# A change to a kernel

A Trainium2 kernel in raw Bass. Each change is traced through the code before it is run; then its result is given, and at the end why.

## The inputs

From the reference program:

~~~python
kernel_name = 'mk_xattn_ffn_d2_seqx_r8_4cc5ed'
~~~

The reference program's inputs, by name, type and shape:

~~~text
x: float32 [32, 128, 128]
ctx_1024: float32 [32, 128, 128]
mask_BxSxS2_ik1: int32 [32, 128, 128]
L0_xattn_Wq: float32 [128, 128]
L0_xattn_Wk: float32 [128, 128]
L0_xattn_Wv: float32 [128, 128]
L0_xattn_Wo: float32 [128, 128]
L0_ffn_W1: float32 [512, 128]
L0_ffn_b1: float32 [512]
L0_ffn_W2: float32 [128, 512]
L0_ffn_b2: float32 [128]
L1_xattn_Wq: float32 [128, 128]
L1_xattn_bq: float32 [128]
L1_xattn_Wk: float32 [32, 128]
L1_xattn_bk: float32 [32]
L1_xattn_Wv: float32 [32, 128]
L1_xattn_bv: float32 [32]
L1_xattn_Wo: float32 [128, 128]
L1_xattn_bo: float32 [128]
L1_xattn_ln_g: float32 [128]
L1_xattn_ln_b: float32 [128]
L1_ffn_wg_red: float32 [16, 128]
L1_ffn_wg: float32 [8, 16]
L1_ffn_w1: float32 [8, 128, 512]
L1_ffn_b1: float32 [8, 512]
L1_ffn_w2: float32 [8, 512, 128]
L1_ffn_b2: float32 [8, 128]
~~~

## The kernel

This version passes the check below. Parts that the changes do not touch are left out, as marked.

~~~python
from contextlib import ExitStack
from functools import partial
import numpy as np
import concourse.bass as bass
from concourse import mybir
ALU = mybir.AluOpType
ACT = mybir.ActivationFunctionType
AX = mybir.AxisListType
F32 = mybir.dt.float32
BF16 = mybir.dt.bfloat16
F16 = mybir.dt.float16
I32 = mybir.dt.int32
B, S, D = 32, 128, 128
HEADS, DK = 16, 8
KV1 = 4
FF = 512
FC = FF // 128
EXPERTS, GATE = 8, 16
QUARTERS = 4
HQ = HEADS // QUARTERS
PAIR = 2 * S
PAIRS = B // 2
BODY = 6
AHEAD = 8
START = -4
EARLY = 8
NB = (B - AHEAD) // BODY
QSLOT = (0, 0, 1, 0, 1, 2)
KSLOT = (0, 1, 0, 2, 1, 0)
SLOTS = len(QSLOT)
FIRST_SLOTS, LAST_SLOTS = (0, 2), (1, 4, 3, 5)
ONES = float(np.uint32(0x3F803F80).view(np.float32))
STRIDE = 8
MAXROW = SLOTS
TILE = 64
VW = DK + 1
VCOL = 32
# ... lines 38 to 44 stand in the diff
LN_EPS = 1e-5
RW = 2 * D + 4
SCORE_AT, TOKEN_AT = 2 * D, 2 * D + 1
TOKENS = B * S
BLOCKS = B + EXPERTS - 1
DUMMIES = BLOCKS - B
REGION = TOKENS + 128
TURNS = 3
SLOTS_OF_P = 3
UNITS = ((0, 6), (6, 12), (12, 18), (18, 22), (22, 26), (26, 28), (28, 30), (30, 32))
UNIT_AT = {end + 3: n for n, (_, end) in enumerate(UNITS)}
SPREAD, HALF_SPREAD = 3, 4
PICKED_AT = {at + (2 if n < SPREAD else 1 if n < HALF_SPREAD else 0): n for at, n in UNIT_AT.items()}
MOST = max(end - lo for lo, end in UNITS)
LAST = B + 6
BIG_ROUND = 12582912.0
def build(nc, a, out):
    ctx = ExitStack()
    with ctx:
        def sb(name, shape, dt=F32):
            return ctx.enter_context(nc.sbuf_tensor(name, shape, dt))
        sems = {}
        def sem(name):
            if name not in sems:
                sems[name] = ctx.enter_context(nc.semaphore(name))
            return sems[name]
        def count(value):
            return max(value, 0) if isinstance(value, int) else value
        SCORE = ctx.enter_context(nc.psum_tensor("score", [128, 2, 512], F32))
        SCORET = ctx.enter_context(nc.psum_tensor("scoreT", [128, 2, 512], F32))
        bank = [SCORE[:, 0, :], SCORE[:, 1, :], SCORET[:, 0, :], SCORET[:, 1, :]]
        bank += [ctx.enter_context(nc.psum_tensor(f"bank{i}", [128, 512], F32)) for i in range(4, 8)]
        PVOUT = bank[4]
        MAXT = bank[7][:, 264:328].bitcast(BF16)
        XNT, VAL = bank[5][:, 0:PAIR], bank[5][:, PAIR:PAIR + D + KV]
        HEADED = bank[4][:, PAIR:PAIR + HEADS * HALF]
        QK = bank[6]
        OUTT, OUTP, OUTX = bank[7][:, 0:128], bank[7][:, 136:264], bank[6][:, 272:408]
        SUMS, FOLD = bank[7][:, 328:330], bank[7][:, 376:512]
        RANKS = bank[7][:, 376:376 + MOST * EXPERTS]
        BASE = bank[6][:, PAIR:PAIR + 2 * EXPERTS]
        XR = sb("XR", [128, B, RW])
        X = XR[:, :, D:2 * D]
        LX = XR[:, :, D - EXPERTS:2 * D]
        LOGITS = XR[:, :, D - EXPERTS:D]
        MASK = XR[:].bitcast(BF16)[:, :, 0:S]
        eye = sb("eye", [128, 128])
        eyeb = sb("eyeb", [128, 128], BF16)
        ones = sb("ones", [128, 128])
        warm = sb("warm", [128, 1])
        negI = sb("negI", [128, 128], BF16)
        upper = sb("upper", [128, 128], BF16)
        cosT = sb("cosT", [128, 128])
        sinT = sb("sinT", [128, 128])
        W0 = sb("W0", [128, 5, 128])
        WV = sb("WV", [128, D + KV])
        W1Q = sb("W1Q", [128, 128])
        W1X = sb("W1X", [128, EXPERTS + 128])
        W1OT = sb("W1OT", [128, 128])
        W1G = sb("W1G", [128, EXPERTS + 128])
        lnb = sb("lnb", [128, 128])
        bob = sb("bob", [128, 128])
        bias1 = sb("bias1", [128, EXPERTS + 128])
        Wcp = sb("Wcp", [128, EXPERTS])
        Wc = sb("Wc", [128, EXPERTS])
        cols = sb("cols", [128, 8])
        rowsb = sb("rowsb", [128, 3, 128])
        F1 = sb("F1", [128, FF])
        F1b = sb("F1b", [128, FC])
        F2 = sb("F2", [128, FC, 128])
        WGR = sb("WGR", [GATE, 128])
        wgr = sb("wgr", [EXPERTS, GATE])
        ME = sb("ME", [128, EXPERTS, FF + FC + D])
        M2 = sb("M2", [128, EXPERTS, FC, 128])
        adj = M2[:].bitcast(I32).rearrange("p e c n -> p (e c) n")
        rank = sb("rank", [128, EXPERTS])
        ctxT = [sb(f"ctxT{i}", [128, PAIR]) for i in range(3)]
        xst = sb("xst", [128, B, 6])
        xmv = sb("xmv", [128, B, 2])
        xrs = sb("xrs", [128, B])
# ... lines 125 to 127 left out
        xsh = sb("xsh", [128, B])
# ... lines 129 to 199 left out
        before = sb("before", [128, 128], F16)
# ... lines 201 to 268 left out
        def body_steps(step, first, end, before=None):
# ... lines 270 to 301 left out
        def _(sp):
# ... lines 303 to 414 left out
            for s in range(BODY):
                lo, end = BODY * s, min(BODY * s + BODY, B)
                sp.wait_ge(sem("mask_made"), end // 2)
                for to, at in ((0, TILE), (TILE, 0)):
                    sp.dma_start(SWAPPED[to:to + TILE, s, 0:end - lo, :], MASK[at:at + TILE, lo:end, :]).then_inc(sem("mask_swapped"), 16)
# ... lines 420 to 446 left out
        def _(pe):
# ... lines 448 to 452 left out
            def attention(L, folds={}):
# ... lines 454 to 461 left out
                        pe.wait_ge(sem("xn_ready"), 2 * (p + P0) + 2)
# ... lines 463 to 470 left out
                        mm.then_inc(sem("xn_transposed"), 1)
# ... lines 472 to 497 left out
                def project_k(k, half):
                    p, b = pair(k), turn(k)
                    if is_pair(p):
# ... lines 501 to 504 left out
                        at = SCORE[:, 0, :] if isinstance(p, int) and p == 0 else QK
                        mm = nc.tensor.matmul(at[:, half * PAIR:(half + 1) * PAIR], W0[:, 2 + half, :], ctxT[b][:],
# ... lines 507 to 527 left out
                def masks_of_scoresT(t):
                    for c in range(2):
                        for r in range(2):
                            at = r ^ c
                            rows_ = (MASK[:, t, :], swapped(t))[c][halves(r), :]
                            nc.tensor.matmul(SCORET[:, r, :].rearrange("p (h q) -> p h q", h=HQ)[:, :, halves(at)], rows_,
# ... lines 534 to 584 left out
                def pv(t, half, k):
# ... lines 586 to 595 left out
                    for r in range(2):
                        c = half * 2 + r
                        for i in range(HQ):
                            at = (packed_head(c, i) if L == 0 else c) * VCOL - r * HALF
                            mm = nc.tensor.matmul(PVOUT[VCOL * i:VCOL * (i + 1), half * 128:(half + 1) * 128],
                                                  Vc[:, k % BODY, at:at + VCOL],
# ... lines 602 to 824 left out
        def _(act):
            act.wait_ge(sem("ones_set"), 1)
            nc.scalar.activation(warm[:], ones[:, 0:1], ACT.Exp).then_inc(sem("warm"), 1)
            def attention(L):
# ... lines 829 to 832 left out
                        act.wait_ge(sem("xn_transposed"), p + P0 + 1)
# ... lines 834 to 863 left out
                def exps(t, half, k):
                    if is_batch(t):
# ... lines 866 to 869 left out
                        at = 2 * p_slot(L, k, half)
                        nc.scalar.activation(P32[:, at:at + 2, :], SCORET[:], ACT.Exp, scale=SCALE).then_inc(sem("exp_done"), 1)
# ... lines 872 to 888 left out
                def normalise(k, tiles):
                    p = pair(k)
                    if is_pair(p):
                        if L == 0:
                            group = next(g for g, (_, end) in enumerate(GROUPS) if 2 * p < end)
                            act.wait_ge(sem("shifted0"), 2 * group + 2)
                        else:
                            act.wait_ge(sem("shifted1"), p + 1)
                        act.wait_ge(sem("xn_transposed"), count(p + P0))
                        for i in tiles:
                            x = X[:, 2 * p + i, :] if isinstance(p, int) else X[:, bass.ds(p * 2 + i, 1), :].rearrange("p o d -> p (o d)")
                            at = slice(2 * p + i, 2 * p + i + 1) if isinstance(p, int) else bass.ds(p * 2 + i, 1)
                            nc.scalar.activation(xn[:, i, :], x, ACT.Identity, bias=xsh[:, at], scale=xrs[:, at]
                                                 ).then_inc(sem("xn_ready"), 1)
                def gate_exp(tile):
                    n = unit_of(tile)
                    at = slice(tile, tile + 1)
                    act.wait_ge(sem("m_shifted"), n + 1)
                    act.wait_ge(sem("logits_centred"), n + 1)
                    nc.scalar.activation(ex[:, tile - UNITS[n][0], :], lg[:, tile - UNITS[n][0], :], ACT.Exp, scale=mrstd[:, at]
                                         ).then_inc(sem("gate_exp"), 1)
                def normalise_out(tile):
                    n = unit_of(tile)
                    at = slice(tile, tile + 1)
                    act.wait_ge(sem("m_shifted"), n + 1)
                    act.wait_ge(sem("logits_centred"), n + 1)
                    nc.scalar.activation(XR[:, tile, 0:D], X[:, tile, :], ACT.Identity, bias=mshift[:, at], scale=mrstd[:, at]
# ... lines 916 to 1035 left out
        def _(pool):
# ... lines 1037 to 1051 left out
            def x_shift(name, tiles, n, index):
                nc.gpsimd.tensor_tensor(xsd[:, tiles], xmv[:, tiles, 1], powers[:, 5:6].broadcast_to([128, n]), ALU.add
                                        ).then_inc(sem(name + "_rstd"), 1)
                pool.wait_ge(sem(name + "_rstd"), 3 * index + 1)
                nc.gpsimd.tensor_tensor(xrs[:, tiles], xsd[:, tiles], powers[:, 0:1].broadcast_to([128, n]), ALU.pow
                                        ).then_inc(sem(name + "_rstd"), 1)
                pool.wait_ge(sem(name + "_rstd"), 3 * index + 2)
                nc.gpsimd.tensor_tensor(xsh[:, tiles], xmv[:, tiles, 0], xrs[:, tiles], ALU.mult).then_inc(sem(name + "_rstd"), 1)
                pool.wait_ge(sem(name + "_rstd"), 3 * index + 3)
                nc.gpsimd.tensor_tensor(xsh[:, tiles], zero[:, 0:n], xsh[:, tiles], ALU.subtract).then_inc(sem(name), 2)
# ... lines 1062 to 1064 left out
            def x_group(g):
                lo, end = GROUPS[g]
                pool.wait_ge(sem("x0_stats"), 2 * end)
                x_shift("shifted0", slice(lo, end), end - lo, g)
            def x_rstd(g):
                lo, end = GROUPS[g]
                tiles, n = slice(lo, end), end - lo
                pool.wait_ge(sem("x0_stats"), 2 * end)
                nc.gpsimd.tensor_tensor(xsd[:, tiles], xmv[:, tiles, 1], powers[:, 5:6].broadcast_to([128, n]), ALU.add
                                        ).then_inc(sem("shifted0_rstd"), 1)
                pool.wait_ge(sem("shifted0_rstd"), 2 * g + 3)
                nc.gpsimd.tensor_tensor(xrs[:, tiles], xsd[:, tiles], powers[:, 0:1].broadcast_to([128, n]), ALU.pow
                                        ).then_inc(sem("shifted0_rstd"), 1)
            def attention(L):
# ... lines 1079 to 1087 left out
                        nc.gpsimd.tensor_tensor(full[which][:], rotA[which], rotB[which], ALU.add).then_inc(sem(f"{nm}_full"), 1)
                def cut(k, which):
                    p = pair(k)
                    if is_pair(p) and not by_vector(p, which):
                        nm = "qk"[which]
                        pc = pieces[turn(k)][:, 3 * which:3 * which + 3, :]
                        h, f, r = pc[:, 0, :], full[which][:], rest[which][:]
                        pool.wait_ge(sem(f"{nm}_high"), p + P0 + 1)
                        nc.gpsimd.tensor_tensor(pc[:, 1, :], f, h, ALU.subtract).then_inc(sem(f"{nm}_pieces"), 1)
                        nc.gpsimd.tensor_tensor(r, f, h, ALU.subtract).then_inc(sem(f"{nm}_pieces"), 1)
                        pool.wait_ge(sem(f"{nm}_pieces"), 3 * (p + P0) + 2)
                        nc.gpsimd.tensor_tensor(pc[:, 2, :], r, pc[:, 1, :], ALU.subtract).then_inc(sem(f"{nm}_pieces"), 1)
                def split_max(t, k):
                    if is_batch(t):
                        nm = negmax[:, k % 2]
                        pool.wait_ge(sem("maxima"), 2 * (t + T0) + 2)
                        pool.wait_ge(sem("negmax_transposed"), count(t + T0))
                        nc.gpsimd.tensor_tensor(negp[:, :, 0, :], nm, zero[:, 0:HEADS].rearrange("p (r h) -> p r h", r=2), ALU.add).then_inc(sem("negmax_split"), 1)
                        pool.wait_ge(sem("negmax_split"), 4 * (t + T0) + 1)
                        nc.gpsimd.tensor_tensor(negrest[:], nm, negp[:, :, 0, :], ALU.subtract).then_inc(sem("negmax_split"), 1)
                        nc.gpsimd.tensor_tensor(negp[:, :, 1, :], nm, negp[:, :, 0, :], ALU.subtract).then_inc(sem("negmax_split"), 1)
                        pool.wait_ge(sem("negmax_split"), 4 * (t + T0) + 3)
                        nc.gpsimd.tensor_tensor(negp[:, :, 2, :], negrest[:], negp[:, :, 1, :], ALU.subtract).then_inc(sem("negmax_split"), 1)
                def out_rstd(u):
                    if is_pair(u):
                        tiles = slice(2 * u % BODY, 2 * u % BODY + 2)
                        pool.wait_ge(sem("out_norm1"), 8 * u + 8)
                        pool.wait_ge(sem("attn_added"), count(2 * u + 2 + B - BODY))
                        nc.gpsimd.tensor_tensor(orstd[:, tiles], omv[:, tiles, 1], powers[:, 5:7], ALU.add).then_inc(sem("out_rstd"), 1)
                        pool.wait_ge(sem("out_rstd"), 2 * u + 1)
                        nc.gpsimd.tensor_tensor(orstd[:, tiles], orstd[:, tiles], powers[:, 0:2], ALU.pow).then_inc(sem("out_rstd"), 1)
                def add_bias(k):
                    p = pair(k)
                    if is_pair(p):
                        pool.wait_ge(sem("xn_ready"), 2 * (p + P0) + 2)
                        pool.wait_ge(sem("base_read"), p + 1)
                        x = LX[:, 2 * p:2 * p + 2, :]
                        nc.gpsimd.tensor_tensor(x, x, bias1[:].unsqueeze(1).broadcast_to([128, 2, EXPERTS + 128]), ALU.add
                                                ).then_inc(sem("x_biased"), 1)
                def own_values(k):
                    p, j = pair(k), k % BODY
                    if is_pair(p):
                        v = Vc[:, j:j + 2, 0:KV1 * VCOL].rearrange("p b (h e) -> p b h e", e=VCOL)[:, :, :, 0:DK]
                        bias = rowsb[:, 0, 0:KV1 * DK].rearrange("p (h d) -> p h d", d=DK).unsqueeze(1).broadcast_to([128, 2, KV1, DK])
                        pool.wait_ge(sem("kv_ready"), B)
                        pool.wait_ge(sem("pv_done"), max(2 * B, 4 * (p + P0) - 8))
                        nc.gpsimd.tensor_tensor(v, KVT[:, 1, 2 * p:2 * p + 2, :].rearrange("p b (h d) -> p b h d", d=DK), bias, ALU.add
                                                ).then_inc(sem("v1_ready"), 1)
                def mean_rstd(n):
                    tiles = slice(*UNITS[n])
                    m = UNITS[n][1] - UNITS[n][0]
                    rs = mrstd[:, tiles]
                    pool.wait_ge(sem("m_aggregated"), UNITS[n][1])
                    nc.gpsimd.tensor_tensor(rs, mmv[:, tiles, 1], powers[:, 5:6].broadcast_to([128, m]), ALU.add).then_inc(sem("m_rstd"), 1)
                    pool.wait_ge(sem("m_rstd"), 2 * n + 1)
                    nc.gpsimd.tensor_tensor(rs, rs, powers[:, 0:1].broadcast_to([128, m]), ALU.pow).then_inc(sem("m_rstd"), 1)
                def scattered_at(t):
                    late = {27: (13, 14), 28: (15, 16), 29: (17, 18), 30: (19, 20), 31: (21, 22), 32: (23, 24, 25), 33: (26, 27), 35: (28, 29),
                            37: (30, 31)}
                    return late.get(t, (t - 14,) if t < 27 else ())
                def scatter(t):
                    if is_batch(t):
                        n = unit_of(t)
                        pool.wait_ge(sem("slots_ready"), n + 1)
                        pool.wait_ge(sem("scored"), n + 1)
                        pool.wait_ge(sem("m_normal"), t + 1)
                        nc.gpsimd.indirect_dma_start(out=rows_d, out_offset=bass.IndirectOffsetOnAxis(ap=sloti[:, t:t + 1], axis=0),
                                                     in_=XR[:, t, :], in_offset=None).then_inc(sem("scattered"), 16)
                def step(t, j):
                    split_max(t + 1, j + 1)
                    if L and j % 2 == 1:
                        out_rstd((t - 3) // 2)
                    elif L:
                        cut(j + 4, 0)
                    elif j % 2 == 0:
                        cut(j + 4, 1)
                    else:
                        cut(j + 5, 0)
                    if L == 0:
                        if j % 2 == 0:
# ... lines 1168 to 1176 stand in the diff
                            add_bias(j + 3)
                        if t in UNIT_AT:
                            mean_rstd(UNIT_AT[t])
                        for i in scattered_at(t):
                            scatter(i)
                return step
            step = attention(0)
            for i in range(2):
                nc.gpsimd.memset(stack[i][:].bitcast(F32)[:, :, 0, :], 0.0).then_inc(sem("stacks_cleared"), 1)
            x_group(0)
            x_group(1)
            for t in range(-AHEAD, START):
                run(step, t)
            early = attention(1)
            def ffn_rstd(p, b):
                if is_pair(p):
                    rstd_of("f_xn_ready", p, 2, fmv[:, b], frstd[:, b], 2)
            def ffn_bias(p):
                if is_pair(p):
                    pool.wait_ge(sem("f_xn_ready"), 2 * p + 2)
                    x = X[:, 2 * p:2 * p + 2, :] if isinstance(p, int) else X[:, bass.ds(p * 2, 2), :]
                    nc.gpsimd.tensor_tensor(x, x, rowsb[:, 2:3, :].broadcast_to([128, 2, 128]), ALU.add).then_inc(sem("f_biased"), 1)
            def fill_rot():
                pool.wait_ge(sem("q_full"), PAIRS)
                pool.wait_ge(sem("k_full"), PAIRS)
                nc.gpsimd.memset(rot[:], ONES).then_inc(sem("rot_filled"), 1)
            def low_keys(n):
                at = slice(n * 512, (n + 1) * 512)
                pool.wait_ge(sem("k1_pieces"), 2 * n + 2)
                nc.gpsimd.tensor_tensor(k1pieces[:, 2, at], k1rest, k1pieces[:, 1, at], ALU.subtract).then_inc(sem("k1_low"), 1)
            def ffn_step(p, b):
                ffn_rstd(p + 4, b)
                ffn_bias(p + 2)
                if p in (4, 5):
                    low_keys(p - 4)
                run_early(early, p)
                if b == 1:
                    pool.wait_ge(sem("x1_stats"), 4 * p + 4)
                    x_shift("shifted1", slice(2 * p - 2, 2 * p + 2), 4, p // 2)
                    x_deviation(slice(2 * p - 2, 2 * p + 2), p // 2)
            def gate_norm():
                pool.wait_ge(sem("gate_unit"), 2)
                nc.gpsimd.tensor_tensor(wgn[:, 1:2], wgn[:, 0:1], powers[0:EXPERTS, 4:5], ALU.pow).then_inc(sem("gate_norm"), 1)
            body_steps(step, START, B + 3, {B - 7: gate_norm,
                                            B - 3: partial(ffn_rstd, 0, 0), B - 2: partial(ffn_rstd, 1, 1),
                                            B - 1: partial(ffn_rstd, 2, 0), B + 1: partial(ffn_rstd, 3, 1)})
            pool.wait_ge(sem("weights_loaded"), LOADED)
            pool.wait_ge(sem("ln_folded"), 3)
            ffn_bias(0)
            ffn_bias(1)
            fill_rot()
            every_pair(ffn_step)
            pool.wait_ge(sem("tokens_numbered"), 1)
            body_steps(early, EARLY - AHEAD, LAST)
            def step(j, r, turn):
                pool.wait_ge(sem("b_y_ready"), count(j + 1))
                pool.sem_inc(sem("going_out"), 1)
                at_ = by[r].bitcast(I32)[:, D:D + 1]
                nc.gpsimd.indirect_dma_start(out=out, out_offset=bass.IndirectOffsetOnAxis(ap=at_, axis=0),
                                             in_=by[r][:, 0:D], in_offset=None).then_inc(sem(f"gone_out{r}"), 16)
            every_block(step, 0, BLOCKS)
            for r in range(TURNS):
                pool.wait_ge(sem(f"gone_out{r}"), 16 * (BLOCKS // TURNS))
        @block.vector
        def _(dve):
            nc.vector.memset(ones[:], 1.0).then_inc(sem("ones_set"), 1)
            nc.vector.memset(XR[:, :, SCORE_AT:RW], 0.0).then_inc(sem("tails_cleared"), 1)
            nc.vector.memset(onesh[:], 1.0).then_inc(sem("ones_set"), 1)
            nc.vector.memset(first[:], 0.0).then_inc(sem("ones_set"), 1)
            nc.vector.memset(negp[:], 0.0).then_inc(sem("ones_set"), 1)
            heads = Vc[:].rearrange("p b (h e) -> p (b h) e", e=VCOL)
            nc.vector.memset(heads[:, :, DK + 1:VCOL], 0.0).then_inc(sem("ones_set"), 1)
            nc.vector.memset(heads[:, :, DK], 1.0).then_inc(sem("ones_set"), 1)
            dve.wait_ge(sem("ones_set"), 6)
            nc.vector.memset(first[0:1, 2, EXPERTS:EXPERTS + 1], -128.0 * B).then_inc(sem("ones_set"), 1)
            dve.wait_ge(sem("ones_set"), 7)
            def norm_stats(name, index, n, src, st_, mv_):
                for i in range(n):
                    nc.vector.bn_stats(st_[:, i, :], src(i)).then_inc(sem(name + "_stats"), 1)
                dve.wait_ge(sem(name + "_stats"), index * 2 * n + n)
# ... lines 1257 to 1264 left out
            def attention(L, folds={}, gaps={}):
# ... lines 1266 to 1272 left out
                def rotate(k, which):
# ... lines 1274 to 1280 left out
                    at = SCORE[:, 0, :] if first_k else QK
                    for tab, dst, off in ((cosT, rotA, 0), (sinT, rotB, PAIR)):
                        ins = nc.vector.tensor_tensor(
                            dst[which].rearrange("p (b s) -> p b s", b=2),
                            at[:, off:off + PAIR].rearrange("p (b s) -> p b s", b=2),
# ... lines 1286 to 1330 left out
                            x = X[:, t, :] if isinstance(t, int) else X[:, bass.ds(t, 1), :].rearrange("p o d -> p (o d)")
                            nc.vector.tensor_tensor(x, x, OUTP, ALU.add).then_inc(sem("attn_added"), 1)
                        else:
                            if k % 2 == 0 and is_pair(pair(k + 8)):
                                dve.wait_ge(sem("q_full"), pair(k + 8) + P0 + 1)
                            dve.wait_ge(sem("x_biased"), pair_of(t, k) + 1)
                            dve.wait_ge(sem("out_rstd"), 2 * (t // 2) + 2)
                            nc.vector.scalar_tensor_tensor(LX[:, t, :], OUTX, orstd[:, k % BODY:k % BODY + 1], LX[:, t, :], ALU.mult, ALU.add
                                                           ).then_inc(sem("attn_added"), 1)
                def base_values(k):
                    p = pair(k)
                    if is_pair(p):
                        tiles = slice(2 * p, 2 * p + 2)
                        dve.wait_ge(sem("q_projected"), p + P0 + 1)
                        dve.wait_ge(sem("q_full"), p + P0 + 1)
                        dve.wait_ge(sem("x_deviated"), p + 1)
                        nc.vector.tensor_tensor(LOGITS[:, tiles, :], BASE.rearrange("p (t e) -> p t e", e=EXPERTS),
                                                xsd[:, tiles].unsqueeze(2).broadcast_to([128, 2, EXPERTS]), ALU.mult).then_inc(sem("base_read"), 1)
                def tile_stats(t):
                    if is_batch(t):
                        dve.wait_ge(sem("attn_added"), t + T0 + 1)
                        nc.vector.bn_stats(mstats[:, t, :], X[:, t, :]).then_inc(sem("m_stats"), 1)
                def aggregate(t):
                    if is_batch(t):
                        dve.wait_ge(sem("m_stats"), t + 1)
                        nc.vector.bn_aggr(mmv[:, t, :], mstats[:, t, :]).then_inc(sem("m_aggregated"), 1)
                def unit(n):
                    lo, end = UNITS[n]
                    return slice(lo, end), end - lo
                def per(n):
                    return [128, unit(n)[1], EXPERTS]
                def ranked(n):
                    return rank[:].unsqueeze(1).broadcast_to(per(n))
                def centre(n):
                    tiles, m = unit(n)
                    dve.wait_ge(sem("attn_added"), UNITS[n][1] + T0)
                    nc.vector.tensor_reduce(top[:, 0, tiles], LOGITS[:, tiles, :], AX.X, ALU.max, negate=True).then_inc(sem("topped"), 1)
                    dve.wait_ge(sem("topped"), 3 * n + 1)
                    nc.vector.tensor_tensor(lg[:, 0:m], LOGITS[:, tiles, :], top[:, 0, tiles].unsqueeze(2).broadcast_to(per(n)), ALU.add
                                            ).then_inc(sem("logits_centred"), 1)
                def best(n):
                    _, m = unit(n)
                    dve.wait_ge(sem("logits_centred"), n + 1)
                    nc.vector.scalar_tensor_tensor(cand[:, 0:m], lg[:, 0:m], 0.0, ranked(n), ALU.is_ge, ALU.mult).then_inc(sem("topped"), 1)
                def pick(n):
                    tiles, m = unit(n)
                    dve.wait_ge(sem("topped"), 3 * n + 2)
                    nc.vector.tensor_reduce(top[:, 1, tiles], cand[:, 0:m], AX.X, ALU.max).then_inc(sem("topped"), 1)
                    dve.wait_ge(sem("topped"), 3 * n + 3)
                    nc.vector.tensor_tensor(chosen[:, 0:m], ranked(n), top[:, 1, tiles].unsqueeze(2).broadcast_to(per(n)), ALU.is_equal
                                            ).then_inc(sem("chosen_ready"), 1)
                def read_ranks(n):
                    _, m = unit(n)
                    dve.wait_ge(sem("ranked"), n + 1)
                    nc.vector.tensor_tensor(product[:, 0:m], RANKS[:, 0:m * EXPERTS].rearrange("p (t e) -> p t e", e=EXPERTS), chosen[:, 0:m],
                                            ALU.mult).then_inc(sem("ranks_read"), 1)
                def count_chosen(n):
                    _, m = unit(n)
                    with nc.allow_low_precision("counts are exact"):
                        nc.vector.tensor_reduce(both[:], chosen[:, 0:m].rearrange("p t e -> p e t"), AX.X, ALU.add).then_inc(sem("summed"), 1)
                def slots_of(n):
                    tiles, m = unit(n)
                    dve.wait_ge(sem("ranks_read"), n + 2)
                    with nc.allow_low_precision("row numbers are exact"):
                        nc.vector.tensor_reduce(sloti[:, tiles], product[:, 0:m], AX.X, ALU.add).then_inc(sem("slots_ready"), 1)
                    dve.wait_ge(sem("summed"), 2 * n + 1)
                    nc.vector.tensor_tensor(sums[:], sums[:], both[:], ALU.add).then_inc(sem("summed"), 1)
                def mean_shift(n):
                    tiles, _ = unit(n)
                    dve.wait_ge(sem("m_rstd"), 2 * n + 2)
                    nc.vector.scalar_tensor_tensor(mshift[:, tiles], mmv[:, tiles, 0], -1.0, mrstd[:, tiles], ALU.mult, ALU.mult
                                                   ).then_inc(sem("m_shifted"), 1)
                def score(n):
                    tiles, m = unit(n)
                    dve.wait_ge(sem("gate_exp"), UNITS[n][1])
                    nc.vector.tensor_reduce(top[:, 2, tiles], ex[:, 0:m], AX.X, ALU.add).then_inc(sem("gate_summed"), 1)
                    dve.wait_ge(sem("gate_summed"), n + 1)
                    nc.vector.reciprocal(XR[:, tiles, SCORE_AT], top[:, 2, tiles]).then_inc(sem("scored"), 1)
                def scored_first(t):
                    return UNIT_AT.get(t - 2) if t > 30 else None
# ... lines 1411 to 1419 stand in the diff
                    else:
                        rotate(j + 5, 1)
                    if isinstance(t, int) and t in gaps:
                        gaps[t]()
                    maxima(t + 2, 1, j + 2)
                    denominators(t - 1)
                    norm_out(t - 1)
                    if isinstance(t, int) and t in folds:
                        dve.wait_ge(sem("out_projected"), t - 1)
                        folds[t]()
                    add_out(t - 2, j - 2)
                def at_front(t):
                    for at, n in UNIT_AT.items():
                        if n < SPREAD:
                            if t == at + 3:
                                read_ranks(n)
                        elif t == at + (2 if n < HALF_SPREAD else 1):
                            read_ranks(n)
                            count_chosen(n)
                            slots_of(n)
                def in_gap(t):
                    for at, n in UNIT_AT.items():
                        if t == at:
                            centre(n)
                        if t == at + (1 if n < HALF_SPREAD else 0):
                            best(n)
                        if t == at + (2 if n < SPREAD else 1 if n < HALF_SPREAD else 0):
                            pick(n)
                        if n < SPREAD and t == at + 3:
                            count_chosen(n)
                        if n < SPREAD and t == at + 4:
                            slots_of(n)
                        if t == at + 1:
                            mean_shift(n)
                def step1(t, j):
                    at_front(t)
                    if scored_first(t) is not None:
                        score(scored_first(t))
                    maxima(t + 2, 0, j + 2)
                    add_out(t - 3, j - 3)
                    aggregate(t - 4)
                    tile_stats(t - 3)
                    if j % 2 == 1:
                        base_values(j + 5)
                    in_gap(t)
                    maxima(t + 2, 1, j + 2)
                    denominators(t - 1)
                    norm_out(t - 1)
                    out_stats(t - 1, j - 1)
                    if scored_last(t) is not None:
                        score(scored_last(t))
                step = (step0, step1)[L]
                return step
            def ffn(early):
                def x_of(p):
                    if isinstance(p, int):
                        return lambda i: X[:, 2 * p + i, :]
                    return lambda i: X[:, bass.ds(p * 2 + i, 1), :].rearrange("p o d -> p (o d)")
                def stats_of(p, b):
                    if is_pair(p):
                        norm_stats("f_xn_ready", p, 2, x_of(p), fstats[:, b], fmv[:, b])
                def normalise(p, b):
                    if is_pair(p):
                        dve.wait_ge(sem("f_transposed"), count(p - 1))
                        norm_apply("f_xn_ready", p, 2, x_of(p), fmv[:, b], frstd[:, b], lambda i: fxn[:, b, i, :])
                def add(p):
                    dve.wait_ge(sem("f_biased"), p + 1)
                    for h in range(2):
                        dve.wait_ge(sem("f_down"), 2 * p + h + 1)
                        x = x_of(p)(h)
                        nc.vector.tensor_tensor(x, x, f_result(p, h), ALU.add).then_inc(sem("f_added"), 1)
                def x_stats(p):
                    dve.wait_ge(sem("f_added"), 2 * p + 2)
                    for t in range(2 * p, 2 * p + 2):
                        nc.vector.bn_stats(xst[:, t, :], X[:, t, :]).then_inc(sem("x1_stats"), 1)
                    dve.wait_ge(sem("x1_stats"), 4 * p + 2)
                    for t in range(2 * p, 2 * p + 2):
                        nc.vector.bn_aggr(xmv[:, t, :], xst[:, t, :]).then_inc(sem("x1_stats"), 1)
                def step(p, b):
                    if p < PAIRS - 1:
# ... lines 1500 to 1510 left out
                def cut_keys(n):
                    at = slice(n * 512, (n + 1) * 512)
                    dve.wait_ge(sem("k1_high"), n + 1)
                    dve.wait_ge(sem("k1_low"), n)
                    for dst in (k1pieces[:, 1, at], k1rest):
                        nc.vector.tensor_tensor(dst, k1full[:, n, :], k1pieces[:, 0, at], ALU.subtract).then_inc(sem("k1_pieces"), 1)
# ... lines 1517 to 1601 left out
            def x_shift(g):
                lo, end = GROUPS[g]
                dve.wait_ge(sem("shifted0_rstd"), 2 * g + 4)
                nc.vector.scalar_tensor_tensor(xsh[:, lo:end], xmv[:, lo:end, 0], -1.0, xrs[:, lo:end], ALU.mult, ALU.mult
                                               ).then_inc(sem("shifted0"), 2)
# ... lines 1607 to 1721 left out
def kernel(**inputs):
# ... lines 1723 to 1725 left out
    g = {k: np.asarray(v) for k, v in inputs.items()}
# ... lines 1727 to 1762 left out
    for name, v in arrays.items():
# ... lines 1764 to 1770 left out
~~~

## The check

Each version is built for the chip and then run in the instruction-level simulator with its race detector on. The run must end, and the outputs must be finite and agree with the reference within bounds. A version can fail by a data race, a semaphore race, a deadlock, NaN or inf, wrong values, a read of memory that it has not written, or a refusal by the build. The simulator fills memory that was never written with NaN and refuses most reads of bytes that still belong to an earlier tile.

## Change 1, to the kernel above

~~~diff
--- before.py
+++ after.py
@@ -38,7 +38,7 @@
 KV = 2 * KV1 * DK
 GROUPS1 = B // 4
 HALF = VCOL // 2
-GROUPS_AT = {2: -2, 3: 3, 4: 6, 5: 9, 6: 12}
+RSTD_AT, SHIFTED_AT = {-2: 2, 3: 3, 6: 4, 9: 5, 12: 6}, {-1: 2, 5: 3, 8: 4, 11: 5, 14: 6}
 GROUPS = ((0, 2), (2, 8), (8, 16), (16, 20), (20, 24), (24, 28), (28, 32))
 SCALE = float(1.0 / np.sqrt(np.float32(DK)))
 MASKED = -float(2.0 ** 100)
@@ -1168,9 +1168,8 @@
                             whole(j + 6, 0)
                         else:
                             whole(j + 5, 1)
-                        for g, at in GROUPS_AT.items():
-                            if t == at:
-                                x_rstd(g)
+                        if t in RSTD_AT:
+                            x_rstd(RSTD_AT[t])
                     if L:
                         if j % 2 == 1:
                             own_values(j + 3)
@@ -1411,9 +1410,8 @@
                 def scored_last(t):
                     return UNIT_AT.get(t - 3) if t <= 28 else None
                 def step0(t, j):
-                    for g, at in GROUPS_AT.items():
-                        if t == at + 1:
-                            x_shift(g)
+                    if t in SHIFTED_AT:
+                        x_shift(SHIFTED_AT[t])
                     maxima(t + 2, 0, j + 2)
                     if j % 2 == 0:
                         rotate(j + 6, 0)
~~~

### Trace

1. Hunks, in order.
   - Constants: `GROUPS_AT` goes. `RSTD_AT` maps step to group as -2:2, 3:3, 6:4, 9:5, 12:6. `SHIFTED_AT` maps -1:2, 5:3, 8:4, 11:5, 14:6.
   - Pool step, L == 0: a dictionary lookup picks `x_rstd(g)`, which touches `xsd`, `xrs`, `x0_stats` and `shifted0_rstd`.
   - Vector `step0`: a lookup picks `x_shift(g)`, which touches `xmv`, `xrs`, `xsh`, `shifted0_rstd` and `shifted0`.

2. Old against new placement. Pool had groups 2..6 at steps -2, 3, 6, 9, 12, and the new map inverts exactly that, so the Pool stream is identical. Vector had `t == at + 1`, giving -1, 4, 7, 10, 13. It now has -1, 5, 8, 11, 14. Group 2 is unchanged and groups 3 to 6 move one Vector step later. Each group still appears once, in ascending order.

3. Is `t` a plain integer for the lookup? `body_steps(step, START, B + 3, ...)` drives layer 0 from -4 to 34, and the same `body_steps` drives `early`. There Pool already evaluates `t in UNIT_AT`, `late.get(t, ...)` and `t < 27`. The steps before START come from Python `range(-AHEAD, START)`. The old `t == at` also had to be true exactly once. Keys -2..14 all lie within -4..34, so every call is emitted.

4. Semaphore values. Pool `x_shift` for groups 0 and 1 makes three increments each on `shifted0_rstd`, reaching 6. `x_rstd(2)` makes the seventh, waits `2 * g + 3` = 7, then the eighth. Vector waits `2 * g + 4` = 8. For group 3 the counts are 9 and 10, with a wait of 10. For group 6 they are 15 and 16, with a wait of 16. Pool alone makes these increments in the printed lines and waits on each producer. If Pool runs ahead, a value above the threshold still means the wanted increment happened.

5. `shifted0`: groups 0 and 1 add 2 each from Pool, reaching 4. Vector adds 2 for group 2 (6), group 3 (8), group 4 (10), group 5 (12) and group 6 (14). ACT's `normalise` waits `2 * group + 2`, for example 8 for group 3 and 14 for group 6. Could Vector's increment of group 2 stand in for Pool's of group 1? Vector waits for `shifted0_rstd` 8, which Pool issues after group 1. That placement is untouched, as group 2 stays at -1.

6. Does the delay close a wait cycle? Vector must reach step 5 without needing `xn` of batch 16 (pair 8). Before that, `rotate(j + 6, 0)` at step 4 takes batch 10, pair 5; at step 5 the `x_shift` call stands ahead of `rotate(j + 5, 1)`, also pair 5. Pair 8 is rotated at step 10. `maxima(t + 2, ...)` at step 4 needs batch 6 only.

7. Could ACT be blocked at an early `normalise` with exps queued behind it that Vector needs? ACT's call site is left out. The schedule starts at `-AHEAD` = -8, so pair 0 first appears with a lead of about 8 steps. Group 2 is published at step -1 for batch 8, a lead of 9. The new leads are 16 - 5 = 11, 20 - 8 = 12, 24 - 11 = 13 and 28 - 14 = 14. With a pipeline lead of 8, ACT reaches batch 16 near step 8, three steps after the shift. Batch 28 comes near step 20, six after. The later groups keep more slack than the unchanged one. No cycle appears in the printed lines.

8. Data hazards from the moved write. `xsh[:, lo:end]` is read by ACT only after `shifted0`. Inputs: `xrs` is ordered by the `shifted0_rstd` wait, and Pool writes only other groups' columns meanwhile (group 4 at step 6 writes 20..24, while group 3 reads 16..20). `xmv` for the group was aggregated before Pool's `x0_stats` wait passed, so the chain through Pool covers it. Layer 1 rewrites `xmv`, `xrs` and `xsh` only after `x1_stats`, which Vector raises in the FFN, after step 14 on its own queue.

9. Same-engine neighbours. At step 5 the shift follows step 4's `add_out(t - 2, ...)` and precedes `maxima(7, 0, ...)`. `xsh` is disjoint from their printed operands, and no read of its output follows on Vector. The operand forms are unchanged.

10. Any remaining use of `GROUPS_AT`? The printed lines have none after the diff. The left-out lines cannot be checked, so no fault is asserted there.

11. Weighing: the riskiest access is ACT's read of `xsh` for group 3, whose write now comes at step 5. It is closed by `act.wait_ge(sem("shifted0"), 2 * group + 2)`, and the lead of 11 steps keeps that wait from forming a cycle. The residual risk is a deadlock through unseen ACT placement. The forecast is a pass.

Verdict before the run: it passes the check (chance of passing: 93 in 100).

### Result

The version passed the check. It also gave the right result on a Trainium2 chip.

## Why change 1 passed

A near version failed with a data race:

~~~text
RaceCondition: Single-core race (core 0)
WRITE(xsh) without proper synchronization with prior op READ(xsh) which is Activation instruction #29, but this WRITE is only synchronized with Activation instructions through #23.
Prior Instruction I-8436 : ACT Activation wait:S[xn_transposed]>=4 out=[dt.float32@xn_set:[[256, 128], [1, 128]]] in=[dt.float32@XR_set+2208:[[8320, 128], [1, 128]], dt.float32@xsh_set+8:[[32, 128], [1, 1]], dt.float32@xrs_set+8:[[32, 128], [1, 1]], 0] func=ActivationFunctionType.Identity  update:S[xn_ready]++1
[cut]
~~~

From that version to this one:

~~~diff
--- before.py
+++ after.py
@@ -39,5 +39,5 @@
 GROUPS1 = B // 4
 HALF = VCOL // 2
-GROUPS_AT = {2: -2, 3: 3, 4: 6, 5: 9, 6: 12}
+RSTD_AT, SHIFTED_AT = {-2: 2, 3: 3, 6: 4, 9: 5, 12: 6}, {-1: 2, 5: 3, 8: 4, 11: 5, 14: 6}
 GROUPS = ((0, 2), (2, 8), (8, 16), (16, 20), (20, 24), (24, 28), (28, 32))
 SCALE = float(1.0 / np.sqrt(np.float32(DK)))
@@ -1169,7 +1169,6 @@
                         else:
                             whole(j + 5, 1)
-                        for g, at in GROUPS_AT.items():
-                            if t == at:
-                                x_rstd(g)
+                        if t in RSTD_AT:
+                            x_rstd(RSTD_AT[t])
                     if L:
                         if j % 2 == 1:
@@ -1412,7 +1411,6 @@
                     return UNIT_AT.get(t - 3) if t <= 28 else None
                 def step0(t, j):
-                    for g, at in GROUPS_AT.items():
-                        if t == (at + 1 if t < 0 else at + 2):
-                            x_shift(g)
+                    if t in SHIFTED_AT:
+                        x_shift(SHIFTED_AT[t])
                     maxima(t + 2, 0, j + 2)
                     if j % 2 == 0:
~~~

The change could most easily have broken by emitting a group's `x_shift` twice. `SHIFTED_AT` = `{-1: 2, 5: 3, 8: 4, 11: 5, 14: 6}` names each group once, so in layer 0 `xsh` columns 8 to 15 (group 2) are written only at step -1, before `shifted0` reaches 6. ACT waits on that value before reading them.

The near version tested `t == (at + 1 if t < 0 else at + 2)` over `GROUPS_AT`. For group 2, `at` is -2. At t = -1 the test is -2 + 1, true; at t = 0 it is -2 + 2, true again. The second `x_shift(2)` rewrites columns 8 to 15 with no wait of its own on ACT's readers, since the only wait inside `x_shift` is `shifted0_rstd` at 8. The message fits: the prior read takes `xsh_set+8` and `XR_set+2208`, and 2208 = 8 * 260 + 128, which is tile 8 of `X`, the first of group 2. The write was ordered only through Activation #23, while the read was #29.

The deciding rule comes from the message: a write must be ordered after an earlier read on another engine. Single emission in the code removes the second write. The chip run of this version gave the right result.

The trace in hindsight. Step 2 decided it: "Each group still appears once", recounted from both maps. Step 5 adds the `shifted0` totals 6, 8, 10, 12, 14, which hold only with single emission, and step 8 covers the inputs of the moved write. The leads 9, 11, 12, 13 and 14 in step 7 recount correctly. Step 3 relied on the left-out text of `body_steps`, arguing from the other lookups on `t`. Step 7 guessed at ACT's left-out call site with a lead of 8, and step 10 could not see every use of `GROUPS_AT`. The pass settles all three doubts for this build.

To carry over. When a step-to-work schedule is re-keyed or offset by a condition on the step, list every step at which each group fires; a group firing twice rewrites a buffer that another engine may already be reading.
